# A change to a kernel

A Trainium2 kernel in raw Bass. Each change is traced through the code before it is run; then its result is given, and at the end why.

## The inputs

From the reference program:

~~~python
kernel_name = 'mk_decoder_preln_d1_seqx_r8_6e1b73'
~~~

The reference program's inputs, by name, type and shape:

~~~text
x: float32 [8, 128, 512]
ctx_4096: float32 [8, 128, 512]
itok_BxS2_0_2047: int32 [8, 128]
L0_attn_Wq_down: float32 [512, 64]
L0_attn_Wq_up: float32 [64, 512]
L0_attn_Wq_rope: float32 [512, 8192]
L0_attn_Wkv_down: float32 [512, 64]
L0_attn_Wk_up: float32 [64, 512]
L0_attn_Wv_up: float32 [64, 512]
L0_attn_Wk_rope: float32 [512, 64]
L0_attn_Wo: float32 [512, 512]
L0_xattn_Wq: float32 [512, 512]
L0_xattn_Wk: float32 [512, 128]
L0_xattn_Wv: float32 [512, 128]
L0_xattn_Wo: float32 [512, 512]
L0_ffn_gate_w: float32 [8, 512]
L0_ffn_base_w: float32 [512, 512]
L0_ffn_base_b: float32 [512]
L0_ffn_lora_A: float32 [8, 16, 512]
L0_ffn_lora_B: float32 [8, 512, 16]
~~~

## The kernel

This version passes the check below. Parts that the changes do not touch are left out, as marked.

~~~python
import math
from contextlib import ExitStack
import concourse.bass as bass
from concourse import mybir
F32 = mybir.dt.float32
F16 = mybir.dt.float16
I32 = mybir.dt.int32
ALU = mybir.AluOpType
ACT = mybir.ActivationFunctionType
AX = mybir.AxisListType
P = 128
B, S, DM = 8, 128, 512
TOK = B * S
KT = DM // P
HALF = TOK // 2
EPS = 1e-5
WS = 256.0
H, HD, RD, LAT = 128, 4, 64, 64
GH = 4
NG = H // GH
HT = H // KT
GW = GH * RD
CR = 3 * HD
CROW = RD
MROW = RD + GH * CR
MS = 16.0
ATT_SCALE = float(HD + RD) ** -0.5
VC = HD + 1
XH, NKV, XD_, THETA = 32, 8, 16, 10000.0
REP = XH // NKV
HF = XD_ // 2
XT_H = P // XD_
XS = float(XD_) ** -0.5
XVC = XD_ + 1
KW = NKV * XD_
XROW = P // 2
X3 = 3 * XD_
UQ, UC = XT_H // 2, XT_H // 2 + XT_H // REP
NU = B * KT
TWO_PI = (6.28125, 0.0019340515136718750, 1.2556659146e-06)
MAGIC = 1.5 * 2 ** 23
E, R, SCALING = 8, 16, 2.0
AG = E * R + E
def build(nc, x, ctxT, pos, wdkr, wup, wqr, wo, xwq, xwkv, xwo, bw, ag, lb, bb, out):
    es = ExitStack()
    with es:
        def sem(name):
            return es.enter_context(nc.semaphore(name))
        top = [(nc.sbuf_base + 63) // 64 * 64]
        size = {F32: 4, F16: 2, I32: 4}
        def sb(name, shape, dt=F32):
            n = size[dt]
            for s in shape[1:]:
                n *= s
            at = top[0]
            top[0] = at + (n + 63) // 64 * 64
            return nc.alloc_sbuf_tensor_at(name, shape, dt, offset=at)
        xs = sb("xs", [P, B, DM])
        ident = sb("ident", [P, P])
# ... lines 60 to 82 left out
        before = sb("before", [P, E, E])
# ... lines 84 to 89 left out
        QC = sb("QC", [P, 2, 2, GH, HALF], F16)
        t2_at = top[0]
        QS = sb("QS", [P, 2, 2, GH, HALF], F16)
        KC = sb("KC", [P, 2, TOK], F16)
        KS = sb("KS", [P, TOK], F16)
        pr_at = top[0]
        PR = sb("PR", [P, B, GH * S])
        v_at = top[0]
        V = sb("V", [P, B, H, VC])
        Vg = sb("Vg", [P, 2, B, 32])
        os_at = top[0]
        OS = sb("OS", [P, 2, GH * S])
# ... lines 102 to 118 left out
        CS = sb("CS", [P, 2, TOK], F16)
        assert top[0] <= os_at + 2 * GH * S * 4
        top[0] = end1 - 4 * KT * TOK * 2
        U = sb("U", [P, KT, TOK])
        SU = sb("SU", [P, KT, TOK])
# ... lines 124 to 135 left out
        bias = sb("bias", [P, DM])
# ... lines 137 to 145 left out
        kst = sb("kst", [P, 2, NKV, 2, XROW], F16)
# ... lines 147 to 149 left out
        Al = sb("Al", [P, 3, 2, KT, S], F16)
        rt = sb("rt", [P, 2, DM])
        qr = sb("qr", [P, DM])
        KQ = sb("KQ", [P, 2, UC, S], F16)
        xvz = sb("xvz", [P, B, NKV, 32])
        xm = sb("xm", [P, 4, REP])
        XP = sb("XP", [P, 4, REP, S])
        XPT = sb("XPT", [P, 4, REP, S])
        OW = sb("OW", [P, 2 * S])
        rz = sb("rz", [P, XT_H])
        O2 = sb("O2", [P, 2, DM])
# ... lines 161 to 170 left out
        PS = es.enter_context(nc.psum_tensor("PS", [P, 8, 512], F32))
        PT16 = PS[:, 0, :].bitcast(F16)
        YD = nc.dram_tensor("q_content_parts", [H, CR, TOK], F16, kind="Internal").ap()
        XD = nc.dram_tensor("k_content_parts", [H, CR, TOK], F16, kind="Internal").ap()
        OD = nc.dram_tensor("head_outputs", [NG, GH * VC, GH, B, S], F32, kind="Internal").ap()
# ... lines 176 to 200 left out
        s_kv, s_kvo, s_kvr, s_kx = sem("kv_ready"), sem("kv_out"), sem("k_roped"), sem("k_spread")
# ... lines 202 to 209 left out
        s_xvz, s_ow, s_bk = sem("xv_zeros"), sem("xo_copied"), sem("xo_turned")
        s_xqa, s_qst, s_kst = sem("xq_added"), sem("xq_high"), sem("xk_parts")
        s_xt, s_kq = sem("kq_turned"), sem("kq_out")
        s_s, s_xm, s_ex, s_pt = sem("xs_ready"), sem("xmax_ready"), sem("xexp_ready"), sem("pT_ready")
        s_pe = [sem("pT_out0"), sem("pT_out1")]
        s_xo, s_xon = sem("xo_ready"), sem("xo_out")
        s_ot, s_oT, s_oTl, s_o2, s_x2 = sem("oT_ready"), sem("oT_high"), sem("oT_low"), sem("o2_ready"), sem("x2_ready")
        s_xb, s_lg, s_ge = sem("bias_added"), sem("low_ready"), sem("low_out")
# ... lines 218 to 220 left out
        EARLY = 6
        FIRST, LAST = -2 * KT, (B + 3) * KT - 3
        bQ, bA, bB, bM, bO = (0, 1), (2, 3), (4, 5), 6, 7
        def base_bank(v):
            return bF[1] if v < B - 2 else 2 + v % 2
        bT = (0, 1, 6, 7)
        block = es.enter_context(nc.Block())
        def latents(CS, KS):
            return [(CS[:, w], 2 + t, RD * w, t) for w in range(2) for t in range(2)] + \
                [(KS, 4 + t, RD * t, t) for t in range(2)]
        def looped(eng, step, first, last):
            with eng.Fori(0, (last - first + 1) // 2) as i:
                step(2 * i + first, 1)
                step(2 * i + first + 1, 0)
        def spelled(step, first, last):
            for g in range(first, last + 1):
                step(g, g % 2)
        def reached(g, first, behind=0):
            return not isinstance(g, int) or first <= g < NG + behind
        @block.sync
        def _(sp):
# ... lines 242 to 255 left out
            def store(T):
                sp.wait_ge(s_uh, 4 * (T + 1))
                sp.wait_ge(s_ul, 4 * (T + 1))
                for p, (q, k) in enumerate([(0, 2), (0, 3), (1, 2)]):
                    for D, w in ((YD, q), (XD, k)):
                        sp.dma_start(D[HT * T:HT * (T + 1), HD * p:HD * (p + 1), :],
                                     stg[:, w, T, :]).then_inc(s_yx[T > 0], 16)
            def contents(g, par):
                if not isinstance(g, int) or g >= 2:
                    sp.wait_ge(s_b, 8 * (g - 1))
                for j in range(GH):
                    r = CROW + CR * j
                    sp.dma_start(QC[r:r + CR, par, :, j, :], YD[bass.ds(g * GH + j, 1)].rearrange("h r k -> (h r) k")
                                 ).then_inc(s_y[par], 16)
                sp.dma_start(KC[CROW:MROW, par, :], XD[bass.ds(g * GH, GH)].rearrange("h r k -> (h r) k")
                             ).then_inc(s_y[par], 16)
            def q_again(g, par, t):
                sp.wait_ge(s_qh, 8 * g + 4 * (t + 1))
                sp.dma_start(QS[RD:P, par, t], QC[0:RD, par, t]).then_inc(s_qd[t], 16)
            def maxima(g, par, t):
                sp.wait_ge(s_me, 2 * g + t + 1)
                sp.dma_start(QC[MROW:MROW + 1, par, t], mT[:, t, :]).then_inc(s_md[t], 16)
            def outputs(g, t):
                sp.wait_ge(s_oe, 2 * g + t + 1)
                for b in range(4):
                    sp.dma_start(OD[bass.ds(g, 1), :, :, 4 * t + b, :].rearrange("a r j q -> (a r) j q"),
                                 OS[32 * b:32 * b + GH * VC, t, :]).then_inc(s_od[t], 16)
# ... lines 283 to 302 left out
            def gather(T, j):
                for t in range(2):
                    sp.wait_ge(s_od[t], 64 * (T + 1) * NG // KT)
                src = OD[T * NG // KT:(T + 1) * NG // KT].rearrange("g r j b q -> g r j (b q)")
                rows = slice(j * P // GH, (j + 1) * P // GH)
                sums = src[:, VC * j + HD:VC * (j + 1), j, :].to_broadcast([NG // KT, HD, TOK])
                sp.dma_start(U[rows, T, :], src[:, VC * j:VC * j + HD, j, :]).then_inc(s_ud[T], 16)
                sp.dma_start(SU[rows, T, :], sums).then_inc(s_ud[T], 16)
# ... lines 311 to 331 left out
            sp.wait_ge(s_q, 4 * NG)
            sp.dma_start(lb_sb[:], lb).then_inc(s_ffn, 16)
            sp.dma_start(bias[:], bb.to_broadcast([P, DM])).then_inc(s_ffn, 16)
            for b in range(B):
                sp.wait_ge(s_x3, b + 1)
                sp.dma_start(out[b], xs[:, b, :]).then_inc(s_out, 16)
            sp.wait_ge(s_out, 16 * B)
        @block.gpsimd
        def _(pool):
            nc.gpsimd.memset(ident[:], 0.0).then_inc(s_pch, 1)
            pool.wait_ge(s_pch, 1)
            nc.gpsimd.affine_select(out=ident[:], in_=ident[:], compare_op=ALU.not_equal, fill=1.0,
                                    base=0, pattern=[[-1, P]], channel_multiplier=1).then_inc(s_id, 1)
# ... lines 345 to 349 left out
            nc.gpsimd.memset(before[:], 1.0).then_inc(s_con, 1)
            pool.wait_ge(s_con, 1)
            nc.gpsimd.affine_select(out=before[:], in_=before[:], compare_op=ALU.is_gt, fill=0.0, base=0,
                                    pattern=[[1, E], [-1, E]], channel_multiplier=0).then_inc(s_con, 1)
            pool.wait_ge(n_var[0], 1)
            nc.gpsimd.tensor_tensor(rstd[:, 0], rstd[:, 0], power[:].to_broadcast([P, B]), ALU.pow).then_inc(n_sd[0], 1)
            pool.wait_ge(n_sd[0], 1)
            nc.gpsimd.memset(QC[RD:P], 0.0).then_inc(s_zero, 1)
            pool.wait_ge(s_zero, 1)
            nc.gpsimd.memset(KC[96:P], MS).then_inc(s_zero, 1)
            pool.wait_ge(s_zero, 2)
            nc.gpsimd.memset(Vg[:], 0.0).then_inc(s_zero, 1)
            pool.wait_ge(s_zero, 3)
            def split(g, par):
                if not isinstance(g, int) or g >= 2:
                    pool.wait_ge(s_q, 4 * (g - 1))
                pool.wait_ge(s_w[par], 8 * (g - par) + 16)
                scale = wscale[:].to_broadcast([P, KT, GW])
                nc.gpsimd.tensor_tensor(Wh[:, par], Wraw[:, par], scale, ALU.mult).then_inc(s_pch, 1)
                pool.wait_ge(s_pch, 2 * g + 2)
                nc.gpsimd.tensor_tensor(Wraw[:, par], Wraw[:, par], scale, ALU.mult).then_inc(s_pch, 1)
                pool.wait_ge(s_pch, 2 * g + 3)
                nc.gpsimd.tensor_tensor(Wl[:, par], Wraw[:, par], Wh[:, par], ALU.subtract).then_inc(s_ws, 1)
            def values(g, par):
                if not isinstance(g, int) or g >= 2:
                    pool.wait_ge(s_pv, 2 * (g - 1))
                nc.gpsimd.tensor_copy(
                    Vg[:, par, :, 0:GH * VC],
                    V[:].rearrange("p b h c -> p b (h c)")[:, :, bass.ds(g * (GH * VC), GH * VC)]).then_inc(s_vg, 1)
            split(0, 0)
            split(1, 1)
            pool.wait_ge(s_ce, 6)
            for i in range(2):
                nc.gpsimd.tensor_copy(KC[0:RD, i, :], KS[0:RD, :]).then_inc(s_kc, 1)
            pool.wait_ge(s_kv, B)
            nc.gpsimd.memset(V[:, :, :, HD], 1.0).then_inc(s_zero, 1)
            pool.wait_ge(s_uv, B)
            pool.wait_ge(s_zero, 4)
            values(0, 0)
            def step(g, par):
                if reached(g, 2, 1):
                    values(g - 1, 1 - par)
                if reached(g, 1, -1):
                    split(g + 1, 1 - par)
            spelled(step, 1, 2)
            looped(pool, step, 3, 30)
            spelled(step, 31, NG)
            pool.wait_ge(s_pv, 2 * NG)
            nc.gpsimd.tensor_copy(id16[:], ident[:])
            nc.gpsimd.memset(kst[:], 0.0)
            nc.gpsimd.memset(xvz[:], 0.0).then_inc(s_xvz, 1)
            nc.gpsimd.memset(qst[:], 0.0).then_inc(s_kx, 1)
            pool.wait_ge(s_xvz, 1)
            nc.gpsimd.tensor_copy(xvz[:, :, :, 0:XVC], xv[:]).then_inc(s_xvz, 1)
            pool.wait_ge(s_kx, 1)
            def inverse(n, b):
                if 0 <= b < B:
                    pool.wait_ge(n_var[n], b + 1)
                    nc.gpsimd.tensor_tensor(rstd[:, n, b:b + 1], rstd[:, n, b:b + 1], power[:], ALU.pow).then_inc(n_sd[n], 1)
            pool.wait_ge(s_ffn, 80)
            for u in range(FIRST, LAST):
                b, r = (u + 1) // KT, (u + 1) % KT
                if r == 0 and 0 <= b - 2 < B:
                    v = b - 2
                    pool.wait_ge(n_xn[2], v + 1)
                    nc.gpsimd.tensor_tensor(xs[:, v, :], xs[:, v, :], bias[:], ALU.add).then_inc(s_xb, 1)
                if r == 1 and 0 <= b + 1 < B:
                    v = b + 1
                    pool.wait_ge(s_xqp, v + 1)
                    if v >= 2:
                        pool.wait_ge(s_xt, KT * (v - 1))
                    q, t = (w.rearrange("p (h d) -> p h d", d=XD_) for w in (qr[:], rt[:, 0]))
                    part = [qst[:, v % 2, :, XD_ * i:XD_ * (i + 1)] for i in range(3)]
                    t1 = rt[:, 1].rearrange("p (h d) -> p h d", d=XD_)
                    nc.gpsimd.tensor_tensor(part[0], t, t1, ALU.add).then_inc(s_qst, 1)
                    nc.gpsimd.tensor_tensor(part[1], t, t1, ALU.add)
                    pool.wait_ge(s_qst, v + 1)
                    pool.wait_ge(s_xqa, v + 1)
                    nc.gpsimd.tensor_tensor(part[2], q, part[0], ALU.subtract).then_inc(s_xqr, 1)
                if r == 2:
                    inverse(1, b + 2)
                if r == 2 and 0 <= b + 2 < B:
                    v = b + 2
                    if v >= 2:
                        pool.wait_ge(s_xt, KT * (v - 1))
                    k = krc[:, v, :, None, :].to_broadcast([P, NKV, 2, XD_])
                    part = [kst[:, v % 2, :, :, XD_ * i:XD_ * (i + 1)] for i in range(3)]
                    nc.gpsimd.tensor_copy(part[0], k).then_inc(s_kst, 1)
                    nc.gpsimd.tensor_copy(part[2], k)
                    pool.wait_ge(s_kst, 2 * v + 1)
                    nc.gpsimd.tensor_tensor(part[1], k, part[0], ALU.subtract).then_inc(s_kst, 1)
                if r == 3:
                    inverse(2, b - 1)
        @block.scalar
        def _(act):
            act.wait_ge(s_wd, 16)
            nc.scalar.activation(wd_h[:], wd_raw[:], ACT.Copy, scale=WS).then_inc(s_wdh, 1)
            act.wait_ge(s_kw, 16)
            nc.scalar.activation(kvw_h[:], kvw_raw[:], ACT.Copy, scale=WS).then_inc(s_kvh, 1)
            for b in range(B):
                act.wait_ge(n_tp[0], b + 1)
                nc.scalar.activation(XTh[:, :, b * S:(b + 1) * S],
                                     PS[:, bT[b % 4], :].rearrange("p (k s) -> p k s", k=KT), ACT.Copy).then_inc(n_th[0], 1)
            for k in range(KT):
                act.wait_ge(s_ctx[k], 16)
                nc.scalar.activation(CTh[:, k], ctx_raw[:, k], ACT.Copy).then_inc(s_kvh, 1)
            act.wait_ge(s_up, 16)
            nc.scalar.activation(up_h[:], up[:], ACT.Copy, scale=WS).then_inc(s_wdh, 1)
            for n, (to, bank, r, t) in enumerate(latents(CS, KS)):
                act.wait_ge(s_c, (1, 2, 2, 2, 3, 4)[n])
                nc.scalar.activation(to[0:RD, t * HALF:(t + 1) * HALF], PS[r:r + RD, bank, :], ACT.Copy,
                                     scale=1 / WS).then_inc(s_ce, 1)
            act.wait_ge(s_con, 2)
            for b in range(B):
# ... lines 464 to 469 left out
                nc.scalar.activation(krc[:, b], kv[:, 0], ACT.Copy, scale=1 / WS)
                nc.scalar.activation(xv[:, b, :, 0:XD_], kv[:, 1], ACT.Copy, scale=1 / WS).then_inc(s_kvo, 1)
            for u in range(16):
                act.wait_ge(s_u, u + 1)
                T, w, t = u // 4, u // 2 % 2, u % 2
                nc.scalar.activation(stg[:, 2 * w, T, t * HALF:(t + 1) * HALF], PS[:, bT[u % 4], :],
                                     ACT.Copy, scale=1 / WS).then_inc(s_uh, 1)
            act.wait_ge(s_zero, 4)
            for b in range(B):
                act.wait_ge(s_u, 17 + b)
                nc.scalar.activation(V[:, b, :, 0:HD], PS[:, bT[b % 4], :].rearrange("p (h d) -> p h d", d=HD),
                                     ACT.Copy, scale=1 / WS).then_inc(s_uv, 1)
            act.wait_ge(s_kvr, B)
            def q_high(g, par, c):
                t, p = c // 2, c % 2
                if c == 0 and (not isinstance(g, int) or g >= 2):
                    act.wait_ge(s_b, 8 * (g - 1))
                act.wait_ge(s_q, 4 * g + c + 1)
                for h in range(2):
                    nc.scalar.activation(QC[0:RD, par, t, 2 * p + h, :],
                                         PS[RD * h:RD * (h + 1), bQ[c % 2], :], ACT.Copy, scale=1 / WS).then_inc(s_qh, 1)
            def exps(g, b):
                act.wait_ge(s_b, 8 * g + b + 1)
                if not isinstance(g, int) or g >= 1:
                    act.wait_ge(s_pv, 2 * g - 1 + b // 4)
                nc.scalar.activation(PR[:, b, :], PS[:, bB[b % 2], :], ACT.Exp, scale=ATT_SCALE).then_inc(s_e, 1)
            def o_out(g, t):
                act.wait_ge(s_pv, 2 * g + t + 1)
                if not isinstance(g, int) or g >= 1:
                    act.wait_ge(s_od[t], 64 * g)
                nc.scalar.activation(OS[:, t, :], PS[:, bO, :], ACT.Copy).then_inc(s_oe, 1)
            def step(g, par):
                for t in range(2):
# ... lines 503 to 521 left out
            for h, w in ((Wxh, wx_raw), (woh, xwo_sb), (bwh, bw_raw), (agh, ag_raw)):
                nc.scalar.activation(h[:], w[:], ACT.Copy, scale=WS).then_inc(s_xh, 1)
            def norm_high(n, b, bank, used):
                if 0 <= b < B:
                    act.wait_ge(n_tp[n], b + 1)
                    if b >= 2:
                        act.wait_ge(used, b - 1)
                    nc.scalar.activation(Ah[:, n, b % 2], PS[:, bank, :].rearrange("p (k s) -> p k s", k=KT),
                                         ACT.Copy).then_inc(n_th[n], 1)
            def probs_out(u, h):
                act.wait_ge(s_pt, 2 * u + h + 1)
                if u >= 2:
                    act.wait_ge(s_xo, u - 1)
                nc.scalar.activation(XPT[:, (2 * u + h) % 4].rearrange("p j q -> p (j q)"), PS[:, 4 + h, :],
                                     ACT.Copy).then_inc(s_pe[h], 1)
            def exp_half(n):
                act.wait_ge(s_xm, n + 1)
                if n >= 4:
                    act.wait_ge(s_pt, n - 3)
                for j in range(REP):
                    last = nc.scalar.activation(XP[:, n % 4, j], PS[:, 2 + n % 2, j * S:(j + 1) * S], ACT.Exp,
                                                bias=xm[:, n % 4, j:j + 1])
                last.then_inc(s_ex, 1)
            def turned_out(u):
                if 0 <= u + 2 < NU:
                    v = u + 2
                    act.wait_ge(s_xt, v + 1)
                    if v >= 2:
                        act.wait_ge(s_s, 2 * (v - 1))
                    nc.scalar.activation(KQ[:, v % 2].rearrange("p c s -> p (c s)"), PT16[:, 0:UC * S], ACT.Copy).then_inc(s_kq, 1)
            for u in range(FIRST, LAST):
                b, r = (u + 1) // KT, (u + 1) % KT
                turned_out(u)
                if r == 1 and 0 <= b - 3 < B:
                    v = b - 3
                    act.wait_ge(s_lt, v + 1)
                    if v >= 2:
                        act.wait_ge(s_f, v - 1)
                    nc.scalar.activation(lowT[:, v % 2], PS[:, 0, 3 * S:], ACT.Copy, scale=WS).then_inc(s_lT, 1)
                if r == 3 and 0 <= b - 2 < B:
                    act.wait_ge(s_gx, b - 1)
                    nc.scalar.activation(ex[:], ex[:], ACT.Exp).then_inc(s_gy, 1)
                if r == 1:
                    norm_high(2, b - 2, bF[0], s_f)
                if r == 2 and 0 <= b - 2 < B:
                    v = b - 2
                    act.wait_ge(s_lg, v + 1)
                    if v >= 2:
                        act.wait_ge(s_lt, v - 1)
                    nc.scalar.activation(low[:, v % 2, :], PS[:, bF[1], 0:AG], ACT.Copy, scale=1 / WS).then_inc(s_ge, 1)
                if r == 2 and 0 <= b - 1 < B:
                    v = b - 1
# ... lines 574 to 577 left out
                                         ).then_inc(s_oT, 1)
                if r == 3:
                    norm_high(1, b + 2, bF[0], s_xq)
                if 0 <= u < NU and r % 2 == 1:
                    probs_out(u, 0)
                if 0 <= u - 1 < NU:
                    act.wait_ge(s_xo, u)
                    if u >= 2:
                        act.wait_ge(s_bk, u - 1)
                    nc.scalar.activation(OW[:], PS[:, 1, 0:2 * S], ACT.Copy).then_inc(s_ow, 1)
                if 0 <= u + 1 < NU:
                    exp_half(2 * u + 2)
                if 0 <= u < NU:
                    probs_out(u, 1)
                if 0 <= u + 1 < NU:
                    exp_half(2 * u + 3)
        @block.vector
        def _(dve):
            chain = [0]
            def link(ins):
                chain[0] += 1
                ins.then_inc(s_dch, 1)
                dve.wait_ge(s_dch, chain[0])
# ... lines 601 to 645 left out
            def rope(q, t, nh, b, co, si):
                q = q.rearrange("p (h a f) -> p h a f", a=2, f=HF)
                t = [t[:, i, :].rearrange("p (h a f) -> p h a f", a=2, f=HF) for i in range(2)]
                nc.vector.tensor_tensor(t[0], q, co[:, b, None, None, :].to_broadcast([P, nh, 2, HF]), ALU.mult)
                nc.vector.tensor_tensor(t[1][:, :, 0, :], q[:, :, 1, :], si[:, b, 0, None, :].to_broadcast([P, nh, HF]), ALU.mult)
                return nc.vector.tensor_tensor(t[1][:, :, 1, :], q[:, :, 0, :], si[:, b, 1, None, :].to_broadcast([P, nh, HF]), ALU.mult)
# ... lines 652 to 674 left out
            def q_low(g, par, c):
                t, p = c // 2, c % 2
                for h in range(2):
                    dve.wait_ge(s_qh, 8 * g + 2 * c + h + 1)
                    j = 2 * p + h
                    nc.vector.scalar_tensor_tensor(QS[0:RD, par, t, j, :], PS[RD * h:RD * (h + 1), bQ[c % 2], :], 1 / WS,
                                                   QC[0:RD, par, t, j, :], ALU.mult, ALU.subtract).then_inc(s_ql, 1)
            def row_max(g, par, b):
                dve.wait_ge(s_a, 8 * g + b + 1)
                nc.vector.tensor_reduce(mneg[:, par, b // 4, :, b % 4],
                                        PS[:, bA[b % 2], :].rearrange("p (j k) -> p j k", j=GH),
                                        AX.X, ALU.max, negate=True).then_inc(s_m, 1)
            def max_out(g, t):
                dve.wait_ge(s_mt, 2 * g + t + 1)
                if not isinstance(g, int) or g >= 1:
                    dve.wait_ge(s_md[t], 16 * g)
                nc.vector.tensor_scalar(mT[:, t, :], PS[0:16, bM, 0:S], 1 / MS, None, ALU.mult).then_inc(s_me, 1)
            def step(g, par):
                if reached(g, 1, 1):
# ... lines 694 to 709 left out
            def piece(g, n):
                if isinstance(g, int) and g >= 13 and (g - 13) % 8 < 3 and (g - 13) // 8 < KT - 1:
                    m = 3 * ((g - 13) % 8) + n
                    if m < B:
                        normalise((g - 13) // 8, m)
            def normalise(T, b):
                sl = slice(b * S, (b + 1) * S)
                dve.wait_ge(s_ud[T], 32 * GH)
                link(nc.vector.reciprocal(SU[:, T, sl], SU[:, T, sl]))
                nc.vector.tensor_tensor(U[:, T, sl], U[:, T, sl], SU[:, T, sl], ALU.mult).then_inc(s_un, 1)
# ... lines 720 to 729 left out
            def norm_stats(n, b):
                if 0 <= b < B:
                    link(nc.vector.bn_stats(stats[:, n, :], xs[:, b, :]))
                    link(nc.vector.bn_aggr(mv[:, n, b, :], stats[:, n, :]))
                    nc.vector.tensor_scalar(rstd[:, n, b:b + 1], mv[:, n, b, 1:2], EPS, None, ALU.add).then_inc(n_var[n], 1)
            def norm_rows(n, b):
                if 0 <= b < B:
                    dve.wait_ge(n_sd[n], b + 1)
                    if b >= 2:
                        dve.wait_ge(n_tp[n], b - 1)
                    nc.vector.tensor_scalar(pn[:, n, b % 2], xs[:, b, :], mv[:, n, b, 0:1], rstd[:, n, b:b + 1],
                                            ALU.subtract, ALU.mult).then_inc(n_xn[n], 1)
            def norm_low(n, b, bank):
                if 0 <= b < B:
                    dve.wait_ge(n_th[n], b + 1)
                    nc.vector.tensor_tensor(Al[:, n, b % 2], PS[:, bank, :].rearrange("p (k s) -> p k s", k=KT),
                                            Ah[:, n, b % 2], ALU.subtract).then_inc(n_tl[n], 1)
            def x_max(n):
                dve.wait_ge(s_s, n + 1)
                if n >= 4:
                    dve.wait_ge(s_ex, n - 3)
                nc.vector.tensor_reduce(xm[:, n % 4], PS[:, 2 + n % 2, :].rearrange("p (j k) -> p j k", j=REP),
                                        AX.X, ALU.max, negate=True).then_inc(s_xm, 1)
            def p_turned(n):
                dve.wait_ge(s_pt, n + 1)
                if n >= 4:
                    dve.wait_ge(s_xo, n // 2 - 1)
                nc.vector.tensor_copy(XPT[:, n % 4].rearrange("p j q -> p (j q)"), PS[:, 4, :]).then_inc(s_pe[0], 1)
            def x_outputs(u):
                b, t = u // KT, u % KT
                dve.wait_ge(s_bk, u + 1)
                if t == 0 and b >= 2:
                    dve.wait_ge(s_ot, b - 1)
                o = PS[:, 1, 2 * S:4 * S].rearrange("p (i g h c) -> p i g h c", i=2, g=2, h=2)
                link(nc.vector.reciprocal(rz[:].rearrange("p (g i h) -> p i g h", g=2, h=2), o[:, :, :, :, XD_]))
                to = O2[:, b % 2, t * P:(t + 1) * P].rearrange("p (g i h d) -> p g i h d", g=2, i=2, h=2)
                by = rz[:].rearrange("p (g i h) -> p g i h", g=2, i=2)
                for i in range(2):
                    last = nc.vector.tensor_tensor(to[:, :, i], o[:, i, :, :, 0:XD_],
                                                   by[:, :, i, :, None].to_broadcast([P, 2, 2, XD_]), ALU.mult)
                last.then_inc(s_xon, 1)
                dve.wait_ge(s_xon, u + 1)
            def gate_first(b):
                dve.wait_ge(s_ge, b + 1)
                lg = low[:, b % 2, E * R:AG]
                link(nc.vector.tensor_reduce(mx[:], lg, AX.X, ALU.max))
                nc.vector.tensor_scalar(ex[:], lg, mx[:], None, ALU.subtract).then_inc(s_gx, 1)
                one, other = lg[:, :, None].to_broadcast([P, E, E]), lg[:, None, :].to_broadcast([P, E, E])
                nc.vector.tensor_tensor(gt[:], other, one, ALU.is_gt)
                link(nc.vector.tensor_tensor(eq[:], other, one, ALU.is_equal))
                link(nc.vector.tensor_tensor(eq[:], eq[:], before[:], ALU.mult))
                link(nc.vector.tensor_tensor(gt[:], gt[:], eq[:], ALU.add))
                link(nc.vector.tensor_reduce(rank[:], gt[:], AX.X, ALU.add))
            def gate_last(b):
                dve.wait_ge(s_gy, b + 1)
                link(nc.vector.scalar_tensor_tensor(ex[:], rank[:], 1.5, ex[:], ALU.is_lt, ALU.mult))
                link(nc.vector.tensor_reduce(mx[:], ex[:], AX.X, ALU.add))
                link(nc.vector.reciprocal(mx[:], mx[:]))
                link(nc.vector.tensor_scalar(ex[:], ex[:], mx[:], SCALING, ALU.mult, ALU.mult))
                l = low[:, b % 2, 0:E * R].rearrange("p (e r) -> p e r", r=R)
                nc.vector.tensor_tensor(l, l, ex[:, :, None].to_broadcast([P, E, R]), ALU.mult).then_inc(s_lw, 1)
                dve.wait_ge(s_lw, b + 1)
            def x1(v):
                dve.wait_ge(s_o1, v + 1)
                nc.vector.tensor_tensor(xs[:, v, :], xs[:, v, :], PS[:, v % EARLY, :], ALU.add).then_inc(s_x1, 1)
            x1(0)
            dve.wait_ge(s_x1, 1)
            for u in range(FIRST, LAST):
                b, r = (u + 1) // KT, (u + 1) % KT
                if 0 <= u + 1 < NU:
                    x_max(2 * u + 2)
                if r == 1:
                    norm_low(2, b - 2, bF[0])
                    if 0 <= b - 3 < B:
# ... lines 804 to 812 left out
                                            O2h[:, v % 2], ALU.subtract).then_inc(s_oTl, 1)
                if r == 3:
                    norm_low(1, b + 2, bF[0])
                if 0 <= u + 1 < NU:
                    x_max(2 * u + 3)
                if r == 3:
                    if 0 <= b - 1 < B:
                        v = b - 1
                        dve.wait_ge(s_o2, v + 1)
                        nc.vector.scalar_tensor_tensor(xs[:, v, :], PS[:, bF[1], :], 1 / WS, xs[:, v, :],
                                                       ALU.mult, ALU.add).then_inc(s_x2, 1)
                        dve.wait_ge(s_x2, v + 1)
                if 0 <= u < NU and r % 2 == 0:
                    p_turned(2 * u)
                if 0 <= u - 1 < NU:
                    x_outputs(u - 1)
                if r == 0:
# ... lines 830 to 867 left out
        def _(pe):
            mm = nc.tensor.matmul
            def parts(bank, xh, xl, wh, wl, c0, c1, start=True, stop=True):
                for k in range(KT):
                    for n, (xt, wt) in enumerate([(xh, wh), (xh, wl), (xl, wh)]):
                        last = mm(PS[:, bank, 0:c1 - c0], xt[:, k], wt[:, k, c0:c1],
                                  start=(start and k == 0 and n == 0), stop=(stop and k == KT - 1 and n == 2))
                return last
# ... lines 876 to 955 left out
            def max_turn(g, par, t):
                pe.wait_ge(s_m, 8 * g + 4 * t + 4)
                if not isinstance(g, int) or g >= 1 or t >= 1:
                    pe.wait_ge(s_me, 2 * g + t)
                nc.tensor.transpose(PS[0:16, bM, 0:S], mneg[:, par, t].rearrange("p j b -> p (j b)"), ident[:]).then_inc(s_mt, 1)
            def scores(g, par, b):
                t = b // 4
                if b % 4 == 0:
                    pe.wait_ge(s_md[t], 16 * (g + 1))
                    pe.wait_ge(s_qd[t], 16 * (g + 1))
                    pe.wait_ge(s_ql, 8 * g + 4 * t + 4)
                if not isinstance(g, int) or g >= 1 or b >= 2:
                    pe.wait_ge(s_e, 8 * g + b - 1)
                mm(PS[:, bB[b % 2], :].rearrange("p (j q) -> p j q", j=GH), KC[0:MROW + 1, par, b * S:(b + 1) * S],
                   QC[0:MROW + 1, par, t, :, b % 4 * S:(b % 4 + 1) * S], start=True, stop=False)
                mm(PS[:, bB[b % 2], :].rearrange("p (j q) -> p j q", j=GH), KS[:, b * S:(b + 1) * S],
                   QS[:, par, t, :, b % 4 * S:(b % 4 + 1) * S], start=False, stop=True).then_inc(s_b, 1)
            def weigh(g, par, t):
                pe.wait_ge(s_e, 8 * g + 4 * t + 4)
                if t == 0:
                    pe.wait_ge(s_vg, g + 1)
                if not isinstance(g, int) or g >= 1 or t >= 1:
                    pe.wait_ge(s_oe, 2 * g + t)
                for b in range(4):
                    last = mm(PS[32 * b:32 * (b + 1), bO, :], Vg[:, par, 4 * t + b, :], PR[:, 4 * t + b, :],
                              start=True, stop=True)
                last.then_inc(s_pv, 1)
# ... lines 983 to 1012 left out
            def g_is(g, n):
                return isinstance(g, int) and g == n
            def output(v, T):
                pe.wait_ge(s_un, B * T + v + 1)
                last = mm(PS[:, v % EARLY, :], U[:, T, v * S:(v + 1) * S], wo_sb[:, T, :], start=(T == 0), stop=(T == KT - 1))
                if T == KT - 1:
                    last.then_inc(s_o1, 1)
# ... lines 1020 to 1028 left out
                        output(v, T)
            for v in range(3):
                output(v, KT - 1)
            pe.wait_ge(s_kx, 1)
            pe.wait_ge(s_xvz, 2)
            pe.wait_ge(s_xl, 4)
            pe.wait_ge(s_ffn, 80)
            def base(v):
                parts(base_bank(v), Ah[:, 2, v % 2], Al[:, 2, v % 2], bwh, bwl, 0, DM, stop=False)
            last_read = {}
            def take(bank, sem, value):
                if bank in last_read:
                    pe.wait_ge(*last_read[bank])
                last_read[bank] = (sem, value)
            def turn(u):
                b, t = u // KT, u % KT
                if u >= 1:
                    pe.wait_ge(s_kq, u)
                if t == 0:
                    pe.wait_ge(s_xqr, b + 1)
                q = qst[:, b % 2].rearrange("p h r -> p (h r)")
                k = kst[:, b % 2].rearrange("p h a r -> p (h a r)")
                for c in range(UC):
                    src = q[:, (t * UQ + c) * P:(t * UQ + c + 1) * P] if c < UQ else \
                        k[:, (t * (UC - UQ) + c - UQ) * P:(t * (UC - UQ) + c - UQ + 1) * P]
                    last = nc.tensor.transpose(PT16[:, c * S:(c + 1) * S], src, id16[:])
                last.then_inc(s_xt, 1)
            def x_scores(n):
                u = n // 2
                pe.wait_ge(s_kq, u + 1)
                if n >= 2:
                    pe.wait_ge(s_ex, n - 1)
                r = XROW * (n % 2)
                for j in range(REP):
                    last = mm(PS[:, 2 + n % 2, j * S:(j + 1) * S], KQ[r:r + X3, u % 2, j], KQ[r:r + X3, u % 2, UQ + 2 * j // REP],
                              start=True, stop=True)
                last.then_inc(s_s, 1)
            def turn_probs(n):
                pe.wait_ge(s_ex, n + 1)
                if n >= 2:
                    pe.wait_ge(s_pe[n % 2], n // 2)
                for j in range(REP):
                    last = nc.tensor.transpose(PS[:, 4 + n % 2, j * S:(j + 1) * S], XP[:, n % 4, j], ident[:])
                last.then_inc(s_pt, 1)
            def x_weigh(u):
                b, t = u // KT, u % KT
                if u >= 1:
                    pe.wait_ge(s_xon, u)
                for h in range(2):
                    pe.wait_ge(s_pe[h], u + 1)
                for g in range(2):
                    for h in range(2):
                        r = 32 * (2 * g + h)
                        last = mm(PS[r:r + 32, 1, 0:2 * S], xvz[:, b, 2 * t + g, :], XPT[:, (2 * u + h) % 4, 2 * g:2 * g + 2],
                                  start=True, stop=True)
                last.then_inc(s_xo, 1)
            def x_back(u):
                pe.wait_ge(s_ow, u + 1)
                for i in range(2):
                    last = nc.tensor.transpose(PS[:, 1, (2 + i) * S:(3 + i) * S], OW[:, i * S:(i + 1) * S], ident[:])
                last.then_inc(s_bk, 1)
            def norm_turn(n, b, bank):
                if 0 <= b < B:
                    pe.wait_ge(n_xn[n], b + 1)
                    take(bank, n_tl[n], b + 1)
                    for k in range(KT):
                        last = nc.tensor.transpose(PS[:, bank, k * S:(k + 1) * S], pn[:, n, b % 2, k * P:(k + 1) * P], ident[:])
                    last.then_inc(n_tp[n], 1)
            for u in range(FIRST, LAST):
                b, r = (u + 1) // KT, (u + 1) % KT
                if u == -2:
                    pe.wait_ge(s_x1, B)
                if 0 <= u - 2 < NU:
                    x_back(u - 2)
                if r == 1 and 0 <= b - 3 < B:
                    v = b - 3
                    pe.wait_ge(s_lw, v + 1)
                    pe.wait_ge(s_kq, min(u + 2, NU))
                    nc.tensor.transpose(PS[:, 0, 3 * S:], low[:, v % 2, 0:E * R], ident[:]).then_inc(s_lt, 1)
                if 0 <= u + 2 < NU:
                    turn(u + 2)
                if r == 0:
                    if 0 <= b + 1 < B:
                        v = b + 1
                        pe.wait_ge(n_tl[1], v + 1)
                        take(bF[0], s_xqp, v + 1)
                        parts(bF[0], Ah[:, 1, v % 2], Al[:, 1, v % 2], Wxh, Wxl, 0, DM).then_inc(s_xq, 1)
                if r == 1:
                    if 0 <= b - 3 < B:
# ... lines 1118 to 1121 left out
                        pe.wait_ge(s_lT, v + 1)
                        mm(PS[:, base_bank(v), :], lowT[:, v % 2], lb_sb[:], start=False, stop=True).then_inc(s_f, 1)
                    norm_turn(2, b - 2, bF[0])
                if r == 2:
# ... lines 1126 to 1153 left out
                        pe.wait_ge(s_x1, v - EARLY + 1)
                        for T in range(KT):
                            output(v, T)
                for h in range(2):
                    if 0 <= u < NU:
                        turn_probs(2 * u + h)
                    if 0 <= u + 1 < NU:
                        x_scores(2 * u + 2 + h)
                    if h == 0 and 0 <= u - 1 < NU:
                        x_weigh(u - 1)
def kernel(**inputs):
    import numpy as np
    import concourse.bacc as bacc
    from concourse.bass_utils import run_bass_kernel_spmd
    a = {k: np.asarray(v) for k, v in inputs.items()}
    rows = lambda w: np.ascontiguousarray(w.reshape(KT, P, -1).transpose(1, 0, 2))
    arrays = {
        "x": a["x"],
        "ctxT": rows(a["ctx_4096"].reshape(TOK, DM).T),
        "pos": np.ascontiguousarray(a["itok_BxS2_0_2047"].T),
        "wdkr": rows(np.concatenate([a["L0_attn_Wq_down"], a["L0_attn_Wkv_down"], a["L0_attn_Wk_rope"]], 1)),
        "wup": np.ascontiguousarray(np.stack([np.concatenate([a[f"L0_attn_W{w}_up"]] * 2, 0) for w in "qkv"], 1)),
        "wqr": np.ascontiguousarray(a["L0_attn_Wq_rope"].reshape(KT, P, NG, GW).transpose(2, 1, 0, 3)),
        "wo": rows(a["L0_attn_Wo"].reshape(KT, NG // KT, GH, HD, DM).transpose(0, 2, 1, 3, 4).reshape(DM, DM)),
        "xwq": rows(a["L0_xattn_Wq"]),
        "xwkv": rows(np.concatenate([a["L0_xattn_Wk"], a["L0_xattn_Wv"]], 1)),
        "xwo": rows(a["L0_xattn_Wo"]),
        "bw": rows(a["L0_ffn_base_w"].T),
        "ag": rows(np.concatenate([a["L0_ffn_lora_A"].reshape(P, DM).T, a["L0_ffn_gate_w"].T], 1)),
        "lb": np.ascontiguousarray(a["L0_ffn_lora_B"].transpose(0, 2, 1).reshape(P, DM)),
        "bb": a["L0_ffn_base_b"].reshape(1, DM),
    }
    nc = bacc.Bacc("TRN2", target_bir_lowering=False, num_devices=1)
    args = [nc.dram_tensor("in_" + k, v.shape, mybir.dt.from_np(v.dtype), kind="ExternalInput").ap() for k, v in arrays.items()]
    out = nc.dram_tensor("y", (B, S, DM), F32, kind="ExternalOutput").ap()
    build(nc, *args, out)
    r = run_bass_kernel_spmd(nc, [{"in_" + k: np.ascontiguousarray(v) for k, v in arrays.items()}], core_ids=[0])
    return r.results[0]["y"]
~~~

## The check

Each version is built for the chip and then run in the instruction-level simulator with its race detector on. The run must end, and the outputs must be finite and agree with the reference within bounds. A version can fail by a data race, a semaphore race, a deadlock, NaN or inf, wrong values, a read of memory that it has not written, or a refusal by the build. The simulator fills memory that was never written with NaN and refuses most reads of bytes that still belong to an earlier tile.

## Change 1, to the kernel above

~~~diff
--- before.py
+++ after.py
@@ -150,11 +150,11 @@
         Al = sb("Al", [P, 3, 2, KT, S], F16)
         rt = sb("rt", [P, 2, DM])
         qr = sb("qr", [P, DM])
-        KQ = sb("KQ", [P, 2, UC, S], F16)
+        KQ = sb("KQ", [P, 4, UC, S], F16)
         xvz = sb("xvz", [P, B, NKV, 32])
-        xm = sb("xm", [P, 4, REP])
-        XP = sb("XP", [P, 4, REP, S])
-        XPT = sb("XPT", [P, 4, REP, S])
+        xm = sb("xm", [P, 2, 2 * REP])
+        xmT = sb("xmT", [2 * REP, 2, S], F16)
+        XPT = sb("XPT", [P, 2, 2, REP * S])
         OW = sb("OW", [P, 2 * S])
         rz = sb("rz", [P, XT_H])
         O2 = sb("O2", [P, 2, DM])
@@ -210,8 +210,9 @@
         s_xvz, s_ow, s_bk = sem("xv_zeros"), sem("xo_copied"), sem("xo_turned")
         s_xqa, s_qst, s_kst = sem("xq_added"), sem("xq_high"), sem("xk_parts")
         s_xt, s_kq = sem("kq_turned"), sem("kq_out")
-        s_s, s_xm, s_ex, s_pt = sem("xs_ready"), sem("xmax_ready"), sem("xexp_ready"), sem("pT_ready")
-        s_pe = [sem("pT_out0"), sem("pT_out1")]
+        s_s, s_xm, s_ex = sem("xs_ready"), sem("xmax_ready"), sem("xexp_ready")
+        s_xmt, s_xme, s_xmd = sem("xmax_turned"), sem("xmax_out"), sem("xmax_in")
+        s_st = sem("scores_by_key_ready")
         s_xo, s_xon = sem("xo_ready"), sem("xo_out")
         s_ot, s_oT, s_oTl, s_o2, s_x2 = sem("oT_ready"), sem("oT_high"), sem("oT_low"), sem("o2_ready"), sem("x2_ready")
         s_xb, s_lg, s_ge = sem("bias_added"), sem("low_ready"), sem("low_out")
@@ -332,9 +333,20 @@
             sp.wait_ge(s_q, 4 * NG)
             sp.dma_start(lb_sb[:], lb).then_inc(s_ffn, 16)
             sp.dma_start(bias[:], bb.to_broadcast([P, DM])).then_inc(s_ffn, 16)
-            for b in range(B):
+            def x_maxima(u):
+                sp.wait_ge(s_xme, u + 1)
+                for h in range(2):
+                    row = XROW * h + X3
+                    sp.dma_start(KQ[row:row + 1, u % 4, 0:UQ, :], xmT[REP * h:REP * (h + 1), u % 2, :]).then_inc(s_xmd, 16)
+            def result(b):
                 sp.wait_ge(s_x3, b + 1)
                 sp.dma_start(out[b], xs[:, b, :]).then_inc(s_out, 16)
+            for u in range(NU):
+                x_maxima(u)
+                if u % KT == KT - 1 and u // KT >= 3:
+                    result(u // KT - 3)
+            for b in range(B - 3, B):
+                result(b)
             sp.wait_ge(s_out, 16 * B)
         @block.gpsimd
         def _(pool):
@@ -396,12 +408,14 @@
             spelled(step, 31, NG)
             pool.wait_ge(s_pv, 2 * NG)
             nc.gpsimd.tensor_copy(id16[:], ident[:])
-            nc.gpsimd.memset(kst[:], 0.0)
+            nc.gpsimd.memset(kst[:], 0.0).then_inc(s_kx, 1)
             nc.gpsimd.memset(xvz[:], 0.0).then_inc(s_xvz, 1)
             nc.gpsimd.memset(qst[:], 0.0).then_inc(s_kx, 1)
+            pool.wait_ge(s_kx, 2)
+            nc.gpsimd.memset(kst[:, :, :, :, X3], MS).then_inc(s_kx, 1)
             pool.wait_ge(s_xvz, 1)
             nc.gpsimd.tensor_copy(xvz[:, :, :, 0:XVC], xv[:]).then_inc(s_xvz, 1)
-            pool.wait_ge(s_kx, 1)
+            pool.wait_ge(s_kx, 3)
             def inverse(n, b):
                 if 0 <= b < B:
                     pool.wait_ge(n_var[n], b + 1)
@@ -528,27 +542,25 @@
                         act.wait_ge(used, b - 1)
                     nc.scalar.activation(Ah[:, n, b % 2], PS[:, bank, :].rearrange("p (k s) -> p k s", k=KT),
                                          ACT.Copy).then_inc(n_th[n], 1)
-            def probs_out(u, h):
-                act.wait_ge(s_pt, 2 * u + h + 1)
-                if u >= 2:
-                    act.wait_ge(s_xo, u - 1)
-                nc.scalar.activation(XPT[:, (2 * u + h) % 4].rearrange("p j q -> p (j q)"), PS[:, 4 + h, :],
-                                     ACT.Copy).then_inc(s_pe[h], 1)
-            def exp_half(n):
-                act.wait_ge(s_xm, n + 1)
-                if n >= 4:
-                    act.wait_ge(s_pt, n - 3)
-                for j in range(REP):
-                    last = nc.scalar.activation(XP[:, n % 4, j], PS[:, 2 + n % 2, j * S:(j + 1) * S], ACT.Exp,
-                                                bias=xm[:, n % 4, j:j + 1])
-                last.then_inc(s_ex, 1)
+            def x_max_out(u):
+                if 0 <= u < NU:
+                    act.wait_ge(s_xmt, u + 1)
+                    if u >= 2:
+                        act.wait_ge(s_xmd, 32 * (u - 1))
+                    nc.scalar.activation(xmT[:, u % 2, :], PS[0:2 * REP, 0, 3 * S:], ACT.Copy, scale=1 / MS).then_inc(s_xme, 1)
+            def x_exps(u, h):
+                if 0 <= u < NU:
+                    act.wait_ge(s_st, 2 * u + h + 1)
+                    if u >= 2:
+                        act.wait_ge(s_xo, u - 1)
+                    nc.scalar.activation(XPT[:, u % 2, h], PS[:, 4 + h, :], ACT.Exp).then_inc(s_ex, 1)
             def turned_out(u):
                 if 0 <= u + 2 < NU:
                     v = u + 2
                     act.wait_ge(s_xt, v + 1)
-                    if v >= 2:
-                        act.wait_ge(s_s, 2 * (v - 1))
-                    nc.scalar.activation(KQ[:, v % 2].rearrange("p c s -> p (c s)"), PT16[:, 0:UC * S], ACT.Copy).then_inc(s_kq, 1)
+                    if v >= 4:
+                        act.wait_ge(s_st, 2 * (v - 3))
+                    nc.scalar.activation(KQ[:, v % 4].rearrange("p c s -> p (c s)"), PT16[:, 0:UC * S], ACT.Copy).then_inc(s_kq, 1)
             for u in range(FIRST, LAST):
                 b, r = (u + 1) // KT, (u + 1) % KT
                 turned_out(u)
@@ -578,19 +590,14 @@
                                          ).then_inc(s_oT, 1)
                 if r == 3:
                     norm_high(1, b + 2, bF[0], s_xq)
-                if 0 <= u < NU and r % 2 == 1:
-                    probs_out(u, 0)
+                x_max_out(u + 1)
+                x_exps(u, 0)
                 if 0 <= u - 1 < NU:
                     act.wait_ge(s_xo, u)
                     if u >= 2:
                         act.wait_ge(s_bk, u - 1)
                     nc.scalar.activation(OW[:], PS[:, 1, 0:2 * S], ACT.Copy).then_inc(s_ow, 1)
-                if 0 <= u + 1 < NU:
-                    exp_half(2 * u + 2)
-                if 0 <= u < NU:
-                    probs_out(u, 1)
-                if 0 <= u + 1 < NU:
-                    exp_half(2 * u + 3)
+                x_exps(u, 1)
         @block.vector
         def _(dve):
             chain = [0]
@@ -745,16 +752,12 @@
                     nc.vector.tensor_tensor(Al[:, n, b % 2], PS[:, bank, :].rearrange("p (k s) -> p k s", k=KT),
                                             Ah[:, n, b % 2], ALU.subtract).then_inc(n_tl[n], 1)
             def x_max(n):
+                u, h = n // 2, n % 2
                 dve.wait_ge(s_s, n + 1)
-                if n >= 4:
-                    dve.wait_ge(s_ex, n - 3)
-                nc.vector.tensor_reduce(xm[:, n % 4], PS[:, 2 + n % 2, :].rearrange("p (j k) -> p j k", j=REP),
+                if u >= 2:
+                    dve.wait_ge(s_xmt, u - 1)
+                nc.vector.tensor_reduce(xm[:, u % 2, REP * h:REP * (h + 1)], PS[:, 2 + h, :].rearrange("p (j k) -> p j k", j=REP),
                                         AX.X, ALU.max, negate=True).then_inc(s_xm, 1)
-            def p_turned(n):
-                dve.wait_ge(s_pt, n + 1)
-                if n >= 4:
-                    dve.wait_ge(s_xo, n // 2 - 1)
-                nc.vector.tensor_copy(XPT[:, n % 4].rearrange("p j q -> p (j q)"), PS[:, 4, :]).then_inc(s_pe[0], 1)
             def x_outputs(u):
                 b, t = u // KT, u % KT
                 dve.wait_ge(s_bk, u + 1)
@@ -796,8 +799,6 @@
             dve.wait_ge(s_x1, 1)
             for u in range(FIRST, LAST):
                 b, r = (u + 1) // KT, (u + 1) % KT
-                if 0 <= u + 1 < NU:
-                    x_max(2 * u + 2)
                 if r == 1:
                     norm_low(2, b - 2, bF[0])
                     if 0 <= b - 3 < B:
@@ -813,8 +814,9 @@
                                             O2h[:, v % 2], ALU.subtract).then_inc(s_oTl, 1)
                 if r == 3:
                     norm_low(1, b + 2, bF[0])
-                if 0 <= u + 1 < NU:
-                    x_max(2 * u + 3)
+                if 0 <= u + 2 < NU:
+                    x_max(2 * u + 4)
+                    x_max(2 * u + 5)
                 if r == 3:
                     if 0 <= b - 1 < B:
                         v = b - 1
@@ -822,8 +824,6 @@
                         nc.vector.scalar_tensor_tensor(xs[:, v, :], PS[:, bF[1], :], 1 / WS, xs[:, v, :],
                                                        ALU.mult, ALU.add).then_inc(s_x2, 1)
                         dve.wait_ge(s_x2, v + 1)
-                if 0 <= u < NU and r % 2 == 0:
-                    p_turned(2 * u)
                 if 0 <= u - 1 < NU:
                     x_outputs(u - 1)
                 if r == 0:
@@ -1029,7 +1029,7 @@
                         output(v, T)
             for v in range(3):
                 output(v, KT - 1)
-            pe.wait_ge(s_kx, 1)
+            pe.wait_ge(s_kx, 3)
             pe.wait_ge(s_xvz, 2)
             pe.wait_ge(s_xl, 4)
             pe.wait_ge(s_ffn, 80)
@@ -1044,6 +1044,8 @@
                 b, t = u // KT, u % KT
                 if u >= 1:
                     pe.wait_ge(s_kq, u)
+                if u >= 2:
+                    pe.wait_ge(s_xme, u - 1)
                 if t == 0:
                     pe.wait_ge(s_xqr, b + 1)
                 q = qst[:, b % 2].rearrange("p h r -> p (h r)")
@@ -1053,33 +1055,41 @@
                         k[:, (t * (UC - UQ) + c - UQ) * P:(t * (UC - UQ) + c - UQ + 1) * P]
                     last = nc.tensor.transpose(PT16[:, c * S:(c + 1) * S], src, id16[:])
                 last.then_inc(s_xt, 1)
-            def x_scores(n):
-                u = n // 2
+            def x_rough(u):
                 pe.wait_ge(s_kq, u + 1)
-                if n >= 2:
-                    pe.wait_ge(s_ex, n - 1)
-                r = XROW * (n % 2)
+                if u >= 1:
+                    pe.wait_ge(s_xm, 2 * u)
                 for j in range(REP):
-                    last = mm(PS[:, 2 + n % 2, j * S:(j + 1) * S], KQ[r:r + X3, u % 2, j], KQ[r:r + X3, u % 2, UQ + 2 * j // REP],
-                              start=True, stop=True)
-                last.then_inc(s_s, 1)
-            def turn_probs(n):
-                pe.wait_ge(s_ex, n + 1)
-                if n >= 2:
-                    pe.wait_ge(s_pe[n % 2], n // 2)
-                for j in range(REP):
-                    last = nc.tensor.transpose(PS[:, 4 + n % 2, j * S:(j + 1) * S], XP[:, n % 4, j], ident[:])
-                last.then_inc(s_pt, 1)
+                    for h in range(2):
+                        r = XROW * h
+                        last = mm(PS[:, 2 + h, j * S:(j + 1) * S], KQ[r:r + X3, u % 4, j], KQ[r:r + X3, u % 4, UQ + 2 * j // REP],
+                                  start=True, stop=True)
+                        if j == REP - 1:
+                            last.then_inc(s_s, 1)
+            def x_max_turn(u):
+                pe.wait_ge(s_xm, 2 * u + 2)
+                pe.wait_ge(s_kq, min(u + 2, NU))
+                nc.tensor.transpose(PS[0:2 * REP, 0, 3 * S:], xm[:, u % 2], ident[:]).then_inc(s_xmt, 1)
+            def x_scores(u):
+                pe.wait_ge(s_xmd, 32 * (u + 1))
+                if u >= 1:
+                    pe.wait_ge(s_ex, 2 * u)
+                for g in range(2):
+                    for h in range(2):
+                        r = XROW * h
+                        last = mm(PS[:, 4 + h, 2 * g * S:2 * (g + 1) * S].rearrange("p (c q) -> p c q", c=2),
+                                  KQ[r:r + X3 + 1, u % 4, UQ + g], KQ[r:r + X3 + 1, u % 4, 2 * g:2 * g + 2], start=True, stop=True)
+                        if g == 1:
+                            last.then_inc(s_st, 1)
             def x_weigh(u):
                 b, t = u // KT, u % KT
                 if u >= 1:
                     pe.wait_ge(s_xon, u)
-                for h in range(2):
-                    pe.wait_ge(s_pe[h], u + 1)
+                pe.wait_ge(s_ex, 2 * u + 2)
                 for g in range(2):
                     for h in range(2):
                         r = 32 * (2 * g + h)
-                        last = mm(PS[r:r + 32, 1, 0:2 * S], xvz[:, b, 2 * t + g, :], XPT[:, (2 * u + h) % 4, 2 * g:2 * g + 2],
+                        last = mm(PS[r:r + 32, 1, 0:2 * S], xvz[:, b, 2 * t + g, :], XPT[:, u % 2, h, 2 * g * S:2 * (g + 1) * S],
                                   start=True, stop=True)
                 last.then_inc(s_xo, 1)
             def x_back(u):
@@ -1098,15 +1108,16 @@
                 b, r = (u + 1) // KT, (u + 1) % KT
                 if u == -2:
                     pe.wait_ge(s_x1, B)
-                if 0 <= u - 2 < NU:
-                    x_back(u - 2)
                 if r == 1 and 0 <= b - 3 < B:
                     v = b - 3
                     pe.wait_ge(s_lw, v + 1)
                     pe.wait_ge(s_kq, min(u + 2, NU))
+                    pe.wait_ge(s_xme, min(u + 1, NU))
                     nc.tensor.transpose(PS[:, 0, 3 * S:], low[:, v % 2, 0:E * R], ident[:]).then_inc(s_lt, 1)
                 if 0 <= u + 2 < NU:
                     turn(u + 2)
+                if 0 <= u - 2 < NU:
+                    x_back(u - 2)
                 if r == 0:
                     if 0 <= b + 1 < B:
                         v = b + 1
@@ -1154,13 +1165,14 @@
                         pe.wait_ge(s_x1, v - EARLY + 1)
                         for T in range(KT):
                             output(v, T)
-                for h in range(2):
-                    if 0 <= u < NU:
-                        turn_probs(2 * u + h)
-                    if 0 <= u + 1 < NU:
-                        x_scores(2 * u + 2 + h)
-                    if h == 0 and 0 <= u - 1 < NU:
-                        x_weigh(u - 1)
+                if 0 <= u + 2 < NU:
+                    x_rough(u + 2)
+                if 0 <= u + 1 < NU:
+                    x_max_turn(u + 1)
+                if 0 <= u < NU:
+                    x_scores(u)
+                if 0 <= u - 1 < NU:
+                    x_weigh(u - 1)
 def kernel(**inputs):
     import numpy as np
     import concourse.bacc as bacc
~~~

### Trace

1. The diff, in order.
- SBUF: KQ goes from 2 to 4 slots, xm becomes [P,2,8], XP goes, xmT [8,2,S] F16 is new, XPT becomes [P,2,2,512].
- Semaphores: s_pt and s_pe go; s_xmt, s_xme, s_xmd, s_st come.
- SP: new `x_maxima`, two DMAs per unit into KQ rows 48 and 112; the `out` stores are interleaved with it.
- Pool: s_kx now counts 3; kst column X3 is set to MS.
- ACT: `probs_out` and `exp_half` go; `x_max_out` and `x_exps` come; `turned_out` changes slot and wait.
- DVE: `x_max` is re-slotted, moved later and made one unit earlier; `p_turned` goes.
- PE: new `x_rough` (banks 2, 3), `x_max_turn` (bank 0, columns 384 to 511), `x_scores` (banks 4, 5); `x_weigh` is rewired; `x_back` moves behind the low transpose and `turn`.

2. Space: XP (8 KiB per partition) goes. KQ grows from 3072 to 6144 bytes, xmT adds 512, and XPT keeps 8 KiB. The net is a decrease.

3. Constant rows. Is kst column 48 written before its first read? The kst and qst memsets bring s_kx to 2, `pool.wait_ge(s_kx, 2)` precedes the MS memset, and PE waits for 3. Later pool copies fill columns 0 to 47 only. After the transpose, rows 48 and 112 of the k chunks hold 16. Rows 48 and 112 of the q chunks hold zero until the DMA. Closed.

4. Arithmetic. xm holds minus the rough maximum, for j in columns 4h+j. The transpose puts these on 8 partitions, and ACT scales by 1/16 into F16. The DMA moves partitions 4h to 4h+3 into row 64h+48, chunks 0 to 3. Source [4,128] and destination [1,4,128] both hold 512 elements, as with `QC[MROW:MROW+1, par, t], mT[:, t, :]`. `x_scores` contracts 49 rows from partition 0 or 64, giving the score minus the F16-rounded maximum. That rounding is common to all keys of a query and cancels in the division. Output partitions are keys, which is what `x_weigh` needs. Columns 2gS to 2(g+1)S are j = 2g and 2g+1, matching xvz index 2t+g. Values hold.

5. Bank 0: can `x_max_turn(u+1)` overwrite or collide with an ACT read? PT16 uses fp32 columns 0 to 383, and the maxima use 384 to 511. `turned_out` is finished by the wait on s_kq min(u+3, 32). The lowT read at r = 1 is finished by PE's `pe.wait_ge(s_lT, v + 1)` earlier in that trip. `x_max_out(u)` is finished by `turn(u+2)` waiting s_xme u+1. At u = 30 there is no turn, but `x_back(28)` waits s_ow 29. ACT makes that increment in trip 29, after `x_max_out(30)` in strict FIFO. Closed by that line.

6. Banks 2 to 5. `x_rough(u)` waits s_xm 2u, so both earlier reductions are done. `x_scores(u)` waits s_ex 2u, so both earlier exponentials have left banks 4 and 5. XPT slot reuse waits s_xo u-1, which is unit u-2's weigh. The two row tiles write different banks. Before first use, `s_x1 >= B` at u = -2 clears the output banks. Closed.

7. KQ slots: `turned_out` of v waits s_st 2(v-3), so `x_scores(v-4)`, the last reader of the slot, is done. The unit's DMA follows s_xme, which follows `turned_out` of that unit in ACT order. `x_rough` reads rows 0 to 47 and 64 to 111, disjoint from the DMA rows. Closed, provided s_xmd really says which DMA has landed.

8. Is s_xmd unambiguous? The writers are `sp.dma_start(KQ[row:row + 1, u % 4, 0:UQ, :], ...).then_inc(s_xmd, 16)`, twice per unit, all units on one semaphore. SP issues unit u+1's pair on `sp.wait_ge(s_xme, u + 1)`, evaluated for that unit, and waits for no s_xmd of its own.

By hand: ACT trip -1 runs `x_max_out(0)`, s_xme = 1, and DMA pair 0 is issued. PE trip 0 runs `x_max_turn(1)` before `x_scores(0)`. That turn waits s_xm 4 and s_kq 3, neither of which depends on pair 0. ACT trip 0 then runs `x_max_out(1)`, which has no s_xmd wait because u < 2. So s_xme = 2 and SP issues pair 1. Nothing so far has required pair 0 to have landed. `x_scores(0)` waits s_xmd 32 while four DMAs may add to it: 16 from one DMA of pair 0, some from the other, the rest from pair 1.

9. Does a later trip close it? For unit 10, `x_max_out(10)` waits s_xmd 32*9, which covers pairs 0 to 8 and leaves pair 9 free to be in flight. ACT's earlier `x_exps(8, 1)` comes after `x_scores(8)`, which also waits 32*9. Thus pair 8 is settled, but pairs 9 and 10 can overlap. `x_max_turn(10)`, in PE trip 9, precedes `x_scores(9)`, the first wait for pair 9. So the overlap recurs in every trip. At the end, unit 31's wait is for the full 1024 and is unambiguous; the earlier ones are not.

10. Does sharing the SP queue order the pairs? The Trainium skill's DMA page says completion is not FIFO per issuing engine. It also warns that two DMAs in flight sharing one semaphore let a wait pass before the earlier one has landed, and asks for one semaphore per in-flight slot. In the attention stage of this kernel `max_out` waits s_md[t] 16g before the next store on that semaphore, and contents use s_y[par]. So the count of 32(u+1) can be met by other increments, and KQ row 48 or 112 may be read before its write.

11. Deadlock. In the printed lines, PE trip u needs DVE's x_max from trip u-1 and ACT's `turned_out(u)`, and both are reachable. Moving `x_back` behind the low transpose matters if `gate_last` runs in DVE's r = 0 trip after `x_outputs(u-1)`. There, `x_outputs` waits for an `x_back` that PE now issues only after `pe.wait_ge(s_lw, v + 1)`. The call of `gate_last` is in lines left out, so this stays open. It could only appear from b = 3, long after the wait of step 8.

12. Ranking: the ambiguous s_xmd wait comes first, at `x_scores(0)`, and repeats on each trip until the last unit. It needs no unlucky hidden line, since the printed waits allow two pairs in flight on one semaphore. The possible cycle through s_lw and s_bk is second. Values, space and PSUM look sound. The forecast is a semaphore race on s_xmd; a data race on KQ is its consequence.

Verdict before the run: it fails with a semaphore race (chance of passing: 13 in 100).

### Result

The version failed with a semaphore race.

~~~text
SemaphoreRace: PE (I-6503) waits for semaphore $211 xmax_in >= 32, which can be met by SP (I-1410) (incremented it to 16), SP (I-1411) (incremented it to 32) and also by SP (I-1411) (incremented it to 32), SP (I-1413) (incremented it to 48): on hardware the wait may pass after either.
~~~

## Trying a fix

Step 8 found it: PE's wait xmax_in >= 32 is `x_scores(0)`; SP I-1410 and I-1411 are pair 0, I-1413 belongs to pair 1. Alternating units need separate `s_xmd` counts, so the ACT wait before slot reuse keeps each count to one pair in flight.

~~~diff
--- before.py
+++ after.py
@@ -212,5 +212,6 @@
         s_xt, s_kq = sem("kq_turned"), sem("kq_out")
         s_s, s_xm, s_ex = sem("xs_ready"), sem("xmax_ready"), sem("xexp_ready")
-        s_xmt, s_xme, s_xmd = sem("xmax_turned"), sem("xmax_out"), sem("xmax_in")
+        s_xmt, s_xme = sem("xmax_turned"), sem("xmax_out")
+        s_xmd = [sem("xmax_in0"), sem("xmax_in1")]
         s_st = sem("scores_by_key_ready")
         s_xo, s_xon = sem("xo_ready"), sem("xo_out")
@@ -338,5 +339,5 @@
                 for h in range(2):
                     row = XROW * h + X3
-                    sp.dma_start(KQ[row:row + 1, u % 4, 0:UQ, :], xmT[REP * h:REP * (h + 1), u % 2, :]).then_inc(s_xmd, 16)
+                    sp.dma_start(KQ[row:row + 1, u % 4, 0:UQ, :], xmT[REP * h:REP * (h + 1), u % 2, :]).then_inc(s_xmd[u % 2], 16)
             def result(b):
                 sp.wait_ge(s_x3, b + 1)
@@ -547,5 +548,5 @@
                     act.wait_ge(s_xmt, u + 1)
                     if u >= 2:
-                        act.wait_ge(s_xmd, 32 * (u - 1))
+                        act.wait_ge(s_xmd[u % 2], 32 * (u // 2))
                     nc.scalar.activation(xmT[:, u % 2, :], PS[0:2 * REP, 0, 3 * S:], ACT.Copy, scale=1 / MS).then_inc(s_xme, 1)
             def x_exps(u, h):
@@ -1072,5 +1073,5 @@
                 nc.tensor.transpose(PS[0:2 * REP, 0, 3 * S:], xm[:, u % 2], ident[:]).then_inc(s_xmt, 1)
             def x_scores(u):
-                pe.wait_ge(s_xmd, 32 * (u + 1))
+                pe.wait_ge(s_xmd[u % 2], 32 * (u // 2 + 1))
                 if u >= 1:
                     pe.wait_ge(s_ex, 2 * u)
~~~

Pair u+2 is issued only after `x_max_out(u+2)`, whose wait for 32 * (u // 2 + 1) covers pair u and every earlier pair of that parity. PE's wait then has one set of increments. The patch takes one more semaphore and no SBUF. The remaining risk is the order from step 11: the low transpose may wait for work that DVE does after `x_outputs`, while `x_back` stands behind it. That rests on left-out lines and lowers the chance. Chance of passing: 64 in 100.

The patched version passed the check.

The run confirms that one semaphore per parity removes the race and that the step order still ends; the patched version was not run on a chip. The patch cures the fault: pairs u and u+1 may still overlap, and nothing of the change is given up. The forecast's doubt about `x_back` rested on left-out lines and did not come true. No printed line shows the slip elsewhere.

## Why change 1 failed

The rule comes from the message and from the Trainium skill's DMA page: two DMAs in flight on one semaphore can fill each other's count where a wait counts only some of them, and the page asks for one semaphore per in-flight slot. Before the change no DMA carried the maxima: `exp_half` took them from `xm` as its bias.

A chip would be exposed too, by that page: `x_scores` may read row 48 or 112 before the DMA lands. A row still zero only drops a shift common to all keys, so a visible error needs exponentials that overflow or underflow without it (not run).

The trace in hindsight. Step 8 decided it, and step 10 supplied the rule. Step 9 is false in "Thus pair 8 is settled". Pair 9 is issued after `x_max_out(9)`, whose `x_max_turn(9)` PE runs before `x_scores(8)`, so that wait for 288 is as ambiguous as the first one, and so is the 288 of `x_max_out(10)`. Pair 8 may still be reading xmT slot 0 when that slot is rewritten. The overlap the step went on to claim for pairs 9 and 10 stands. The doubt of step 11, which rested on the left-out `gate_last` call, is settled for the simulator: the patched version keeps that PE order and ran to the end, so it lacks the feared cycle.

To carry over. When a change adds DMAs that count on one semaphore, check for each wait whether every increment that it does not count is ordered after that wait or after the increments that it counts. If one is ordered after neither, give each in-flight slot its own semaphore and wait for that slot's count before reusing it. DMAs that every wait counts together, such as the two of one pair, may share one.
